# Vector-engine ordering around the residual and layer-norm buffers (res1, res2, x1) in the pipelined attention and FFN kernel

A Trainium2 kernel in raw Bass, reviewed for correctness before it was run.

## The reference

~~~python
import numpy as np
import jax
import jax.numpy as jnp
def _softmax(x, axis=-1):
    return jax.nn.softmax(x, axis=axis)
def _gelu(x):
    return jax.nn.gelu(x, approximate=True)
def _silu(x):
    return jax.nn.silu(x)
def _sigmoid(x):
    return jax.nn.sigmoid(x)
def _layernorm(x, axis=-1, eps=1e-05):
    m = jnp.mean(x, axis=axis, keepdims=True)
    v = jnp.var(x, axis=axis, keepdims=True)
    return (x - m) / jnp.sqrt(v + eps)
def _scatter_add(tgt, idx, src, axis=0):
    return tgt.at[idx].add(src)
def _segment_sum(src, seg, n):
    return jax.ops.segment_sum(src, seg, n)
kernel_name = 'mk_seq_postln_d1_jaxref_r8_f4a712'
def setup_inputs(seed: int=0):
    np.random.seed(seed)
    _w = jnp.asarray
    def _L0_attn_setup():
        import jax, jax.numpy as jnp
        import numpy as np
        B, T, DM = (2, 256, 128)
        DH = 128
        NH = DM // DH
        ROTARY_BASE = 10000.0
        def fractional_rope(x, base):
            dh = x.shape[-1]
            rot, skip = jnp.split(x, 2, axis=-1)
            width = rot.shape[-1]
            half = width // 2
            t = rot.shape[-2]
            positions = jnp.arange(t)[:, None]
            dims = jnp.arange(half)
            ang_freqs = jnp.power(base, -dims / half)[None, :]
            radians = positions * ang_freqs
            cos = jnp.cos(radians).astype(x.dtype)
            sin = jnp.sin(radians).astype(x.dtype)
            even, odd = jnp.split(rot, 2, axis=-1)
            r_even = even * cos - odd * sin
            r_odd = even * sin + odd * cos
            return jnp.concatenate([r_even, r_odd, skip], axis=-1)
        key = jax.random.key(seed)
        ks = jax.random.split(key, 5)
        scale = (1.0 / DM) ** 0.5
        x = jax.random.normal(ks[0], (B, T, DM), dtype=jnp.float32)
        wq = jax.random.normal(ks[1], (NH, DM, DH), dtype=jnp.float32) * scale
        wk = jax.random.normal(ks[2], (NH, DM, DH), dtype=jnp.float32) * scale
        wv = jax.random.normal(ks[3], (NH, DM, DH), dtype=jnp.float32) * scale
        wo = jax.random.normal(ks[4], (NH * DH, DM), dtype=jnp.float32) * (1.0 / (NH * DH)) ** 0.5
        return {'x': x, 'wq': wq, 'wk': wk, 'wv': wv, 'wo': wo}
    _L0_attn_in = _L0_attn_setup()
    def _L0_ffn_setup():
        import jax, jax.numpy as jnp
        import numpy as np
        def _binarize(w):
            alpha = jax.lax.stop_gradient(jnp.mean(jnp.abs(w), axis=1, keepdims=True))
            bw = alpha * jnp.sign(w)
            return w + jax.lax.stop_gradient(bw - w)
        key = jax.random.key(seed)
        k1, k2, k3, k4, k5 = jax.random.split(key, 5)
        D, H = (128, 512)
        x = jax.random.normal(k1, (64, 196, D), dtype=jnp.float32)
        w1 = jax.random.normal(k2, (H, D), dtype=jnp.float32) * 0.02
        b1 = jax.random.normal(k3, (H,), dtype=jnp.float32) * 0.02
        w2 = jax.random.normal(k4, (D, H), dtype=jnp.float32) * 0.02
        b2 = jax.random.normal(k5, (D,), dtype=jnp.float32) * 0.02
        return {'x': x, 'w1': w1, 'b1': b1, 'w2': w2, 'b2': b2}
    _L0_ffn_in = _L0_ffn_setup()
    _d = {'L0_attn_x': _L0_attn_in['x'], 'L0_attn_wq': _L0_attn_in['wq'], 'L0_attn_wk': _L0_attn_in['wk'], 'L0_attn_wv': _L0_attn_in['wv'], 'L0_attn_wo': _L0_attn_in['wo'], 'L0_ffn_w1': _L0_ffn_in['w1'], 'L0_ffn_b1': _L0_ffn_in['b1'], 'L0_ffn_w2': _L0_ffn_in['w2'], 'L0_ffn_b2': _L0_ffn_in['b2']}
    _x0 = _d['L0_attn_x']
    _d['L0_attn_x'] = jax.random.normal(jax.random.fold_in(jax.random.key(seed), 1), (8, 1024, 128), dtype=_x0.dtype)
    del _x0
    return _d
def reference(L0_attn_x, L0_attn_wq, L0_attn_wk, L0_attn_wv, L0_attn_wo, L0_ffn_w1, L0_ffn_b1, L0_ffn_w2, L0_ffn_b2):
    def _L0_attn_ref(x, wq, wk, wv, wo):
        import jax, jax.numpy as jnp
        import numpy as np
        B, T, DM = (2, 256, 128)
        DH = 128
        NH = DM // DH
        ROTARY_BASE = 10000.0
        def fractional_rope(x, base):
            dh = x.shape[-1]
            rot, skip = jnp.split(x, 2, axis=-1)
            width = rot.shape[-1]
            half = width // 2
            t = rot.shape[-2]
            positions = jnp.arange(t)[:, None]
            dims = jnp.arange(half)
            ang_freqs = jnp.power(base, -dims / half)[None, :]
            radians = positions * ang_freqs
            cos = jnp.cos(radians).astype(x.dtype)
            sin = jnp.sin(radians).astype(x.dtype)
            even, odd = jnp.split(rot, 2, axis=-1)
            r_even = even * cos - odd * sin
            r_odd = even * sin + odd * cos
            return jnp.concatenate([r_even, r_odd, skip], axis=-1)
        b, t, dm = x.shape
        q = jnp.einsum('btd,hdk->bhtk', x, wq)
        k = jnp.einsum('btd,hdk->bhtk', x, wk)
        v = jnp.einsum('btd,hdk->bhtk', x, wv)
        q = fractional_rope(q, ROTARY_BASE)
        k = fractional_rope(k, ROTARY_BASE)
        inv_sqrt_dh = DH ** (-0.5)
        q = q * inv_sqrt_dh
        k = k * inv_sqrt_dh
        s = jnp.einsum('bhik,bhjk->bhij', q, k)
        i = jnp.arange(t)[:, None]
        j = jnp.arange(t)[None, :]
        mask = jnp.less(i, j).astype(s.dtype)
        s = s - 1e+30 * mask
        p = jax.nn.softmax(s, axis=-1)
        o = jnp.einsum('bhij,bhjv->bihv', p, v)
        o = jnp.reshape(o, (b, t, NH * DH))
        return jnp.einsum('bto,od->btd', o, wo)
    def _L0_ffn_ref(x, w1, b1, w2, b2):
        import jax, jax.numpy as jnp
        import numpy as np
        def _binarize(w):
            alpha = jax.lax.stop_gradient(jnp.mean(jnp.abs(w), axis=1, keepdims=True))
            bw = alpha * jnp.sign(w)
            return w + jax.lax.stop_gradient(bw - w)
        bw1 = _binarize(w1)
        h = jnp.einsum('bsd,hd->bsh', x, bw1) + b1
        h = jax.nn.gelu(h, approximate=False)
        bw2 = _binarize(w2)
        out = jnp.einsum('bsh,dh->bsd', h, bw2) + b2
        return out
    x = L0_attn_x
    x = _layernorm(x + _L0_attn_ref(x, L0_attn_wq, L0_attn_wk, L0_attn_wv, L0_attn_wo), axis=-1)
    x = _layernorm(x + _L0_ffn_ref(x, L0_ffn_w1, L0_ffn_b1, L0_ffn_w2, L0_ffn_b2), axis=-1)
    return x
_drawn_inputs = setup_inputs
def setup_inputs(seed=0):
    import zlib
    import numpy as np
    out = dict(_drawn_inputs(seed))
    spreads = {}
    factors = {'L0_attn_wq': 6.157, 'L0_attn_wk': 6.087, 'L0_ffn_b1': 8.0, 'L0_ffn_b2': 2.786}
    for name, (base, spread) in spreads.items():
        noise = np.random.default_rng([zlib.crc32(name.encode()), seed]).standard_normal(out[name].shape)
        drawn = base * np.exp(spread * noise) if base else spread * noise
        out[name] = jnp.asarray(drawn.astype(out[name].dtype))
    for name, factor in factors.items():
        out[name] = (out[name] * factor).astype(out[name].dtype)
    return out
~~~

## The kernel before

This version failed with a data race:

~~~text
RaceCondition: Single-core race (core 0)
WRITE(x1) without proper synchronization with prior op READ(x1) which is DVE instruction #116, but this WRITE is only synchronized with DVE instructions through #115.
Prior Instruction I-2195 : DVE TensorTensor wait:S[s_yT]>=1 out=[dt.float32@res2_set:[[1024, 128], [1, 512]]] in=[dt.float32@turn0_set:[[512, 128], [1, 512]], dt.float32@x1_set:[[1024, 128], [1, 512]]] op=AluOpType.add  update:S[s_res2]++1
Current Instruction I-2199 : DVE TensorScalarPtr wait:S[s_ln1]>=18 out=[dt.float32@x1_set:[[1024, 128], [1, 128]]] in=[dt.float32@res1_set:[[1024, 128], [1, 128]], dt.float32@ln1_set+16:[[72, 128], [1, 1]], dt.float32@ln1_set+64:[[72, 128], [1, 1]]] op0=AluOpType.subtract reverse0=False op1=AluOpType.mult reverse1=False apply_transpose=False is_tensor_scalar_addr=False is_scalar_tensor_tensor=False is_tensor_tensor_scan=False negate_second_output=False 
~~~

~~~python
import numpy as np
import concourse.bass as bass
from concourse import mybir
from contextlib import ExitStack
F32 = mybir.dt.float32
F32R = mybir.dt.float32r
BF16 = mybir.dt.bfloat16
ALU = mybir.AluOpType
ACT = mybir.ActivationFunctionType
AX = mybir.AxisListType
LN_EPS = 1e-5
MASKED = -1e30
def attention_ffn_kernel(nc, x, wq, wk, wv, wo, w1, b1, w2, b2, cos_t, sin_t, out):
    B, T, D = x.shape
    H = w1.shape[0]
    P = 128
    NT = T // P
    NF = H // P
    BANK = 512
    TG = BANK // P
    NG = NT // TG
    ROT = D // 2
    HALF = ROT // 2
    ROW = [P * (r * (r + 1) // 2) for r in range(NT + 1)]
    KEYS = [TG * (g + 1) for g in range(NG)]
    NPT = sum(KEYS)
    LN_STEPS = 9
    MEAN, RSTD = 2, 8
    ctx = ExitStack()
    with ctx:
        def sb(name, shape, dt=F32):
            return ctx.enter_context(nc.sbuf_tensor(name, shape, dt))
        def sem(name):
            return ctx.enter_context(nc.semaphore(name))
        ident = sb("ident", [P, P])
        ident_bf = sb("ident_bf", [P, P], BF16)
        mask_bf = sb("mask_bf", [P, P], BF16)
        minus_half = sb("minus_half", [P, NT])
        halves_c = sb("halves_c", [P, 2, NT])
        inv_d_c = sb("inv_d_c", [P, NT])
        eps_c = sb("eps_c", [P, NT])
        cos_sb = sb("cos_sb", [P, NT, 2, ROT])
        sin_sb = sb("sin_sb", [P, NT, 2, ROT])
        wqk = sb("wqk", [P, 2 * D])
        wqk_hi = sb("wqk_hi", [P, 2 * D], F32R)
        wqk_lo = sb("wqk_lo", [P, 2 * D], F32R)
        wv_sb = sb("wv_sb", [P, D])
        wvT = sb("wvT", [P, D])
        wo_sb = sb("wo_sb", [P, D])
        wvo = sb("wvo", [P, D])
        w1_sb = sb("w1_sb", [P, NF, D])
        w2_sb = sb("w2_sb", [P, H])
        neg1 = sb("neg1", [P, NF, D])
        neg2 = sb("neg2", [P, H])
        sgn1 = sb("sgn1", [P, NF, D])
        sgn2 = sb("sgn2", [P, H])
        sgn1T = sb("sgn1T", [P, NF, P], F32R)
        sgn2T = sb("sgn2T", [P, NF, D], F32R)
        sum1 = sb("sum1", [P, NF])
        sum2 = sb("sum2", [P, 1])
        alpha1 = sb("alpha1", [P, NF])
        alpha2 = sb("alpha2", [P, 1])
        b1_sb = sb("b1_sb", [P, NF])
        b2_sb = sb("b2_sb", [P, 1])
        xq = sb("xq", [P, NT, D])
        xT_hi = sb("xT_hi", [P, T], F32R)
        xT_lo = sb("xT_lo", [P, T], F32R)
        rot_cos = sb("rot_cos", [P, NT * 2, ROT])
        rot_sin = sb("rot_sin", [P, NT * 2, ROT])
        qk_tok = sb("qk_tok", [P, NT * 2, D])
        qkT_hi = sb("qkT_hi", [P, 2, T], F32R)
        qkT_lo = sb("qkT_lo", [P, 2, T], F32R)
        xa = sb("xa", [P, NT, D])
        negmax = sb("negmax", [P, NT])
        rowsum = sb("rowsum", [P, NT])
        rinv = sb("rinv", [P, NT])
        prob = sb("prob", [P, ROW[NT]])
        probT = [sb(f"probT{g}", [P, KEYS[g], BANK]) for g in range(NG)]
        pxT = sb("pxT", [P, NG, BANK])
        res1 = sb("res1", [P, NT, D])
        stat1 = sb("stat1", [P, NT, 6])
        ln1 = sb("ln1", [P, LN_STEPS, NT])
        x1 = sb("x1", [P, NT, D])
        x1T_hi = sb("x1T_hi", [P, T], F32R)
        x1T_lo = sb("x1T_lo", [P, T], F32R)
        hid = sb("hid", [P, NF, T])
        hid_hi = sb("hid_hi", [P, NF, T], F32R)
        hid_lo = sb("hid_lo", [P, NF, T], F32R)
        yT = sb("yT", [P, T])
        res2 = sb("res2", [P, NT, D])
        stat2 = sb("stat2", [P, NT, 6])
        ln2 = sb("ln2", [P, LN_STEPS, NT])
        y_out = sb("y_out", [P, NT, D])
        wide = [ctx.enter_context(nc.psum_tensor(f"wide{i}", [P, 2 * BANK], F32)) for i in range(2)]
        turn = [ctx.enter_context(nc.psum_tensor(f"turn{i}", [P, BANK], F32)) for i in range(2)]
        acc = [ctx.enter_context(nc.psum_tensor(f"acc{i}", [P, BANK], F32)) for i in range(2)]
        s_wqk_in, s_w_in = sem("s_wqk_in"), sem("s_w_in")
        s_xq_in, s_xa_in, s_stored = sem("s_xq_in"), sem("s_xa_in"), sem("s_stored")
        s_const, s_prep, s_prep_pe, s_prep_dve, s_weights = (
            sem("s_const"), sem("s_prep"), sem("s_prep_pe"), sem("s_prep_dve"), sem("s_weights"))
        s_xT, s_qk, s_qkT = sem("s_xT"), sem("s_qk"), sem("s_qkT")
        s_score, s_probT, s_px, s_proj = sem("s_score"), sem("s_probT"), sem("s_px"), sem("s_proj")
        s_x1T, s_up, s_down, s_yT = sem("s_x1T"), sem("s_up"), sem("s_down"), sem("s_yT")
        s_xT_hi, s_skip, s_qkT_hi = sem("s_xT_hi"), sem("s_skip"), sem("s_qkT_hi")
        s_exp, s_probT_out, s_px_out = sem("s_exp"), sem("s_probT_out"), sem("s_px_out")
        s_x1T_hi, s_gelu, s_y_out = sem("s_x1T_hi"), sem("s_gelu"), sem("s_y_out")
        s_xT_lo, s_rot_mul, s_qkT_lo = sem("s_xT_lo"), sem("s_rot_mul"), sem("s_qkT_lo")
        s_max, s_rinv, s_res1, s_stat1, s_x1 = sem("s_max"), sem("s_rinv"), sem("s_res1"), sem("s_stat1"), sem("s_x1")
        s_x1T_lo, s_hid_hi, s_res2, s_stat2, s_y = sem("s_x1T_lo"), sem("s_hid_hi"), sem("s_res2"), sem("s_stat2"), sem("s_y")
        s_rot_add, s_hid_lo, s_ln1, s_ln2 = sem("s_rot_add"), sem("s_hid_lo"), sem("s_ln1"), sem("s_ln2")
        def at(per, c, k):
            return per * c[0] + (per * c[1] + k)
        def run_steps(eng, step):
            for b in (-1, 0, 1):
                step(b)
            with eng.Fori(2, B - 1) as b:
                step(b)
            for b in (B - 1, B, B + 1):
                step(b)
        def stages(b):
            if not isinstance(b, int):
                return True, True, True, True
            return -1 <= b < B - 1, 0 <= b < B, 1 <= b <= B, 2 <= b <= B + 1
        block = ctx.enter_context(nc.Block())
        @block.sync
        def _(sp):
            sp.dma_start(xq[:, :, :], x[0].rearrange("(n p) d -> p n d", p=P)).then_inc(s_xq_in, 16)
            sp.dma_start(wqk[:, 0:D], wq[0]).then_inc(s_wqk_in, 16)
            sp.dma_start(wqk[:, D:2 * D], wk[0]).then_inc(s_wqk_in, 16)
            for j in range(2):
                sp.dma_start(cos_sb[:, :, j, :], cos_t.rearrange("(n p) d -> p n d", p=P)).then_inc(s_w_in, 16)
                sp.dma_start(sin_sb[:, :, j, :], sin_t.rearrange("(n p) d -> p n d", p=P)).then_inc(s_w_in, 16)
            sp.dma_start(wv_sb[:, :], wv[0]).then_inc(s_w_in, 16)
            sp.dma_start(wo_sb[:, :], wo).then_inc(s_w_in, 16)
            sp.dma_start(w1_sb[:, :, :], w1.rearrange("(p f) d -> p f d", f=NF)).then_inc(s_w_in, 16)
            sp.dma_start(w2_sb[:, :], w2).then_inc(s_w_in, 16)
            sp.dma_start(b1_sb[:, :], b1.rearrange("(p f) -> p f", f=NF)).then_inc(s_w_in, 16)
            sp.dma_start(b2_sb[:, :], b2.rearrange("(p a) -> p a", a=1)).then_inc(s_w_in, 16)
            def step(b):
                has_q, has_a, _, has_o = stages(b)
                if has_a:
                    if not (isinstance(b, int) and b == 0):
                        sp.wait_ge(s_res1, at(NT, (b, 0), 0))
                    sp.dma_start(xa[:, :, :], x[b].rearrange("(n p) d -> p n d", p=P)).then_inc(s_xa_in, 16)
                if has_q and has_a:
                    sp.wait_ge(s_xT, at(NG, (b, 0), NG))
                    sp.dma_start(xq[:, :, :], x[b + 1].rearrange("(n p) d -> p n d", p=P)).then_inc(s_xq_in, 16)
                if has_o:
                    sp.wait_ge(s_y, at(1, (b, -2), 1))
                    sp.dma_start(out[b - 2].rearrange("(n p) d -> p n d", p=P), y_out[:, :, :]).then_inc(s_stored, 16)
            run_steps(sp, step)
            sp.wait_ge(s_stored, 16 * B)
        @block.gpsimd
        def _(pool):
            pool.memset(ident[:, :], 0.0).then_inc(s_const, 1)
            pool.memset(ident_bf[:, :], 0.0).then_inc(s_const, 1)
            pool.memset(mask_bf[:, :], 0.0).then_inc(s_const, 1)
            for c, value in ((minus_half[:, :], -0.5), (halves_c[:, :, :], 0.5), (inv_d_c[:, :], 1.0 / D),
                             (eps_c[:, :], LN_EPS)):
                pool.memset(c, value).then_inc(s_const, 1)
            pool.wait_ge(s_const, 7)
            for m in (ident, ident_bf):
                pool.affine_select(out=m[:, :], in_=m[:, :], compare_op=ALU.not_equal, fill=1.0,
                                   base=0, pattern=[[-1, P]], channel_multiplier=1).then_inc(s_const, 1)
            pool.affine_select(out=mask_bf[:, :], in_=mask_bf[:, :], compare_op=ALU.is_ge, fill=MASKED,
                               base=0, pattern=[[-1, P]], channel_multiplier=1).then_inc(s_const, 1)
            def norm_factors(stat, ln, done, c):
                def after(n):
                    pool.wait_ge(done, at(LN_STEPS, c, n))
                mean_e, m2_e, mean_o, m2_o = (stat[:, :, j] for j in (1, 2, 4, 5))
                total, diff, mean, half, m2, part, half2, var, rstd = (ln[:, j, :] for j in range(LN_STEPS))
                pool.tensor_tensor(total, mean_e, mean_o, ALU.add).then_inc(done, 1)
                pool.tensor_tensor(diff, mean_e, mean_o, ALU.subtract).then_inc(done, 1)
                pool.tensor_tensor(m2, m2_e, m2_o, ALU.add).then_inc(done, 1)
                after(2)
                pool.tensor_tensor(ln[:, 2:4, :], ln[:, 0:2, :], halves_c[:, :, :], ALU.mult).then_inc(done, 1)
                after(3)
                pool.tensor_tensor(part, m2, inv_d_c[:, :], ALU.mult).then_inc(done, 1)
                after(4)
                pool.tensor_tensor(half2, half, half, ALU.mult).then_inc(done, 1)
                after(6)
                pool.tensor_tensor(var, part, half2, ALU.add).then_inc(done, 1)
                after(7)
                pool.tensor_tensor(var, var, eps_c[:, :], ALU.add).then_inc(done, 1)
                after(8)
                pool.tensor_tensor(rstd, var, minus_half[:, :], ALU.pow).then_inc(done, 1)
            def step(b):
                has_q, has_a, has_f, has_o = stages(b)
                q, a, f, o = (b, 1), (b, 0), (b, -1), (b, -2)
                if has_o:
                    pool.wait_ge(s_stat2, at(1, o, 1))
                    norm_factors(stat2, ln2, s_ln2, o)
                if has_f:
                    for j in range(NF):
                        pool.wait_ge(s_hid_hi, at(NF, f, j + 1))
                        pool.tensor_tensor(hid_lo[:, j, :], hid[:, j, :], hid_hi[:, j, :].bitcast(F32),
                                           ALU.subtract).then_inc(s_hid_lo, 1)
                if has_q:
                    for h in range(NG):
                        rows = slice(2 * TG * h, 2 * TG * (h + 1))
                        pool.wait_ge(s_rot_mul, at(NG, q, h + 1))
                        pool.tensor_tensor(qk_tok[:, rows, 0:ROT], rot_cos[:, rows, :], rot_sin[:, rows, :],
                                           ALU.add).then_inc(s_rot_add, 1)
                if has_a:
                    pool.wait_ge(s_stat1, at(1, a, 1))
                    norm_factors(stat1, ln1, s_ln1, a)
            run_steps(pool, step)
        def slot_of_probT(g, j):
            return sum(KEYS[:g]) + j
        @block.tensor
        def _(pe):
            pe.wait_ge(s_const, 10)
            pe.wait_ge(s_w_in, 16 * 10)
            pe.transpose(acc[0][:, 0:P], wv_sb[:, :], ident[:, :]).then_inc(s_prep_pe, 1)
            pe.wait_ge(s_prep, 1)
            for f in range(NF):
                ins = pe.transpose(turn[0][:, f * P:(f + 1) * P], sgn1[:, f, :], ident[:, :])
            ins.then_inc(s_prep_pe, 1)
            pe.wait_ge(s_prep, 2)
            for f in range(NF):
                ins = pe.transpose(turn[1][:, f * P:(f + 1) * P], sgn2[:, :].rearrange("d (p f) -> d f p", f=NF)[:, f, :], ident[:, :])
            ins.then_inc(s_prep_pe, 1)
            pe.wait_ge(s_prep, 3)
            pe.matmul(acc[1][:, 0:D], wvT[:, :], wo_sb[:, :], start=True, stop=True).then_inc(s_prep_pe, 1)
            pe.wait_ge(s_weights, 1)
            def step(b):
                has_q, has_a, has_f, _ = stages(b)
                q, a, f, o = (b, 1), (b, 0), (b, -1), (b, -2)
                first = isinstance(b, int) and b <= 1
                def scores(r):
                    n = 1 if r < TG else 2
                    if r in (0, TG):
                        pe.wait_ge(s_qkT_hi, at(2 * NG, a, 2 * n))
                        pe.wait_ge(s_qkT_lo, at(2 * NG, a, 2 * n))
                    if r >= 2:
                        pe.wait_ge(s_exp, at(NT, a, r - 1))
                    me = slice(r * P, (r + 1) * P)
                    parts = [(qkT_hi, qkT_hi), (qkT_hi, qkT_lo), (qkT_lo, qkT_hi)]
                    for lo in range(0, (r + 1) * P, BANK):
                        hi = min(lo + BANK, (r + 1) * P)
                        diagonal = hi == (r + 1) * P
                        for n, (qp, kp) in enumerate(parts):
                            ins = pe.matmul(wide[r % 2][:, lo:hi], qp[:, 0, me], kp[:, 1, lo:hi],
                                            start=n == 0, stop=n == 2 and not diagonal)
                        if diagonal:
                            ins = pe.matmul(wide[r % 2][:, hi - P:hi], ident_bf[:, :], mask_bf[:, :],
                                            start=False, stop=True)
                    ins.then_inc(s_score, 1)
                def turn_x1(h):
                    pe.wait_ge(s_x1, at(NG, f, h + 1))
                    if not first:
                        pe.wait_ge(s_res2, at(NG, o, h + 1))
                    for t in range(TG):
                        ins = pe.transpose(turn[h][:, t * P:(t + 1) * P], x1[:, TG * h + t, :], ident[:, :])
                    ins.then_inc(s_x1T, 1)
                def turn_prob(g, j):
                    u = slot_of_probT(g, j)
                    pe.wait_ge(s_exp, at(NT, a, TG * (g + 1)))
                    if u in (0, 1):
                        if has_f:
                            pe.wait_ge(s_x1T_lo, at(NG, f, u + 1))
                    elif g == 1 and j < 2 and has_q:
                        pe.wait_ge(s_xT_lo, at(NG, q, j + 1))
                    else:
                        pe.wait_ge(s_probT_out, at(NPT, a, u - 1))
                    for i in range(max(j, TG * g), TG * (g + 1)):
                        c = i - TG * g
                        ins = pe.transpose(turn[j % 2][:, c * P:(c + 1) * P],
                                           prob[:, ROW[i] + j * P:ROW[i] + (j + 1) * P], ident[:, :])
                    ins.then_inc(s_probT, 1)
                def weigh(g, j):
                    if g == 0 and j == 0:
                        pe.wait_ge(s_xa_in, at(16, a, 16))
                    pe.wait_ge(s_probT_out, at(NPT, a, slot_of_probT(g, j) + 1))
                    lo = max(j - TG * g, 0) * P
                    ins = pe.matmul(acc[g][:, lo:BANK], xa[:, j, :], probT[g][:, j, lo:BANK],
                                    start=j == 0, stop=j == KEYS[g] - 1)
                    if j == KEYS[g] - 1:
                        ins.then_inc(s_px, 1)
                def project_out(g):
                    pe.wait_ge(s_px_out, at(NG, a, g + 1))
                    for t in range(TG):
                        ins = pe.matmul(acc[g][:, t * D:(t + 1) * D], pxT[:, g, t * P:(t + 1) * P], wvo[:, :],
                                        start=True, stop=True)
                    ins.then_inc(s_proj, 1)
                def turn_x(h):
                    pe.wait_ge(s_xq_in, at(16, q, 16))
                    if has_a:
                        pe.wait_ge(s_probT_out, at(NPT, a, KEYS[0] - 1 + h))
                    for t in range(TG):
                        ins = pe.transpose(turn[h][:, t * P:(t + 1) * P], xq[:, TG * h + t, :], ident[:, :])
                    ins.then_inc(s_xT, 1)
                def up(j):
                    if j == 0:
                        pe.wait_ge(s_x1T_hi, at(NG, f, NG))
                        pe.wait_ge(s_x1T_lo, at(NG, f, NG))
                    if j >= 2:
                        pe.wait_ge(s_gelu, at(NF, f, j - 1))
                    elif has_a:
                        pe.wait_ge(s_exp, at(NT, a, NT - 1 + j))
                    for h in range(NG):
                        cols = slice(h * BANK, (h + 1) * BANK)
                        pe.matmul(wide[j % 2][:, cols], sgn1T[:, j, :], x1T_hi[:, cols], start=True, stop=False)
                        ins = pe.matmul(wide[j % 2][:, cols], sgn1T[:, j, :], x1T_lo[:, cols], start=False, stop=True)
                    ins.then_inc(s_up, 1)
                def project_qk(h):
                    pe.wait_ge(s_xT_hi, at(NG, q, h + 1))
                    pe.wait_ge(s_xT_lo, at(NG, q, h + 1))
                    if has_f:
                        pe.wait_ge(s_gelu, at(NF, f, 3 + h))
                    for t in range(TG):
                        me = slice((TG * h + t) * P, (TG * h + t + 1) * P)
                        cols = slice(t * 2 * D, (t + 1) * 2 * D)
                        pe.matmul(wide[h][:, cols], xT_hi[:, me], wqk_hi[:, :], start=True, stop=False)
                        pe.matmul(wide[h][:, cols], xT_hi[:, me], wqk_lo[:, :], start=False, stop=False)
                        ins = pe.matmul(wide[h][:, cols], xT_lo[:, me], wqk_hi[:, :], start=False, stop=True)
                    ins.then_inc(s_qk, 1)
                def down(j):
                    pe.wait_ge(s_hid_hi, at(NF, f, j + 1))
                    pe.wait_ge(s_hid_lo, at(NF, f, j + 1))
                    for h in range(NG):
                        if j == 0 and has_a:
                            pe.wait_ge(s_res1, at(NT, a, TG * (h + 1)))
                        cols = slice(h * BANK, (h + 1) * BANK)
                        pe.matmul(acc[h][:, :], sgn2T[:, j, :], hid_hi[:, j, cols], start=j == 0, stop=False)
                        ins = pe.matmul(acc[h][:, :], sgn2T[:, j, :], hid_lo[:, j, cols], start=False, stop=j == NF - 1)
                        if j == NF - 1:
                            ins.then_inc(s_down, 1)
                def turn_qk(n):
                    h = n // 2
                    pe.wait_ge(s_rot_add, at(NG, q, h + 1))
                    pe.wait_ge(s_skip, at(NG, q, h + 1))
                    if n >= 2:
                        pe.wait_ge(s_qkT_lo, at(2 * NG, q, n - 1))
                    elif has_a:
                        pe.wait_ge(s_probT_out, at(NPT, a, NPT - 1 + n))
                    for t in range(TG):
                        ins = pe.transpose(turn[n % 2][:, t * P:(t + 1) * P],
                                           qk_tok[:, 2 * (TG * h + t) + n % 2, :], ident[:, :])
                    ins.then_inc(s_qkT, 1)
                def turn_y(h):
                    pe.wait_ge(s_y_out, at(NG, f, h + 1))
                    if has_q:
                        pe.wait_ge(s_qkT_lo, at(2 * NG, q, 3 + h))
                    elif has_a:
                        pe.wait_ge(s_probT_out, at(NPT, a, NPT - 1 + h))
                    for t in range(TG):
                        me = slice((TG * h + t) * P, (TG * h + t + 1) * P)
                        ins = pe.transpose(turn[h][:, t * P:(t + 1) * P], yT[:, me], ident[:, :])
                    ins.then_inc(s_yT, 1)
                if has_a:
                    for r in range(6):
                        scores(r)
                if has_f:
                    turn_x1(0)
                    turn_x1(1)
                if has_a:
                    turn_prob(0, 0)
                    turn_prob(0, 1)
                    scores(6)
                    turn_prob(0, 2)
                    turn_prob(0, 3)
                    scores(7)
                    for j in range(KEYS[0]):
                        weigh(0, j)
                if has_q:
                    turn_x(0)
                    turn_x(1)
                if has_f:
                    up(0)
                if has_a:
                    for j in range(4):
                        turn_prob(1, j)
                if has_f:
                    up(1)
                if has_a:
                    for j in range(4, 8):
                        turn_prob(1, j)
                    for j in range(4):
                        weigh(1, j)
                if has_f:
                    up(2)
                if has_a:
                    for j in range(4, 8):
                        weigh(1, j)
                if has_f:
                    up(3)
                if has_a:
                    project_out(0)
                if has_q:
                    project_qk(0)
                if has_a:
                    project_out(1)
                if has_q:
                    project_qk(1)
                if has_f:
                    for j in range(3):
                        down(j)
                if has_q:
                    turn_qk(0)
                    turn_qk(1)
                if has_f:
                    down(3)
                if has_q:
                    turn_qk(2)
                    turn_qk(3)
                if has_f:
                    turn_y(0)
                    turn_y(1)
            run_steps(pe, step)
        @block.scalar
        def _(act):
            def step(b):
                has_q, has_a, has_f, _ = stages(b)
                q, a, f = (b, 1), (b, 0), (b, -1)
                def exponentials(r):
                    if r == 0 and not (isinstance(b, int) and b == 0):
                        act.wait_ge(s_rinv, at(1, a, 0))
                    act.wait_ge(s_max, at(NT, a, r + 1))
                    act.activation(prob[:, ROW[r]:ROW[r + 1]], wide[r % 2][:, 0:(r + 1) * P], ACT.Exp,
                                   bias=negmax[:, r:r + 1], accum_out=rowsum[:, r:r + 1]).then_inc(s_exp, 1)
                def probT_out(g, j):
                    act.wait_ge(s_probT, at(NPT, a, slot_of_probT(g, j) + 1))
                    lo = max(j - TG * g, 0) * P
                    act.activation(probT[g][:, j, lo:BANK], turn[j % 2][:, lo:BANK], ACT.Copy).then_inc(s_probT_out, 1)
                def high_part(dst, src, ready, per, c, k, done):
                    act.wait_ge(ready, at(per, c, k))
                    act.activation(dst, src, ACT.Copy).then_inc(done, 1)
                def gelu(j):
                    act.wait_ge(s_up, at(NF, f, j + 1))
                    act.activation(hid[:, j, :], wide[j % 2][:, :], ACT.Gelu, bias=b1_sb[:, j:j + 1],
                                   scale=alpha1[:, j:j + 1]).then_inc(s_gelu, 1)
                def px_out(g):
                    act.wait_ge(s_px, at(NG, a, g + 1))
                    act.activation(pxT[:, g, :], acc[g][:, :], ACT.Copy).then_inc(s_px_out, 1)
                def halves(h):
                    return slice(h * BANK, (h + 1) * BANK)
                if has_a:
                    for r in range(6):
                        exponentials(r)
                if has_f:
                    for h in range(NG):
                        high_part(x1T_hi[:, halves(h)], turn[h][:, :], s_x1T, NG, f, h + 1, s_x1T_hi)
                if has_a:
                    probT_out(0, 0)
                    probT_out(0, 1)
                    exponentials(6)
                    probT_out(0, 2)
                    probT_out(0, 3)
                    exponentials(7)
                    px_out(0)
                if has_q:
                    for h in range(NG):
                        high_part(xT_hi[:, halves(h)], turn[h][:, :], s_xT, NG, q, h + 1, s_xT_hi)
                if has_f:
                    if isinstance(b, int) and b == 1:
                        act.wait_ge(s_weights, 1)
                    gelu(0)
                if has_a:
                    for j in range(4):
                        probT_out(1, j)
                if has_f:
                    gelu(1)
                if has_a:
                    for j in range(4, 8):
                        probT_out(1, j)
                if has_f:
                    gelu(2)
                if has_a:
                    px_out(1)
                if has_f:
                    gelu(3)
                if has_q:
                    for h in range(NG):
                        act.wait_ge(s_rot_mul, at(NG, q, h + 1))
                        act.activation(qk_tok[:, 2 * TG * h:2 * TG * (h + 1), ROT:D],
                                       wide[h][:, :].rearrange("p (n d) -> p n d", d=D)[:, :, ROT:D],
                                       ACT.Copy).then_inc(s_skip, 1)
                    for n in range(2):
                        high_part(qkT_hi[:, n % 2, halves(n // 2)], turn[n % 2][:, :], s_qkT, 2 * NG, q, n + 1, s_qkT_hi)
                if has_f:
                    for h in range(NG):
                        act.wait_ge(s_down, at(NG, f, h + 1))
                        act.activation(yT[:, halves(h)], acc[h][:, :], ACT.Identity, bias=b2_sb[:, 0:1],
                                       scale=alpha2[:, 0:1]).then_inc(s_y_out, 1)
                if has_q:
                    for n in range(2, 4):
                        high_part(qkT_hi[:, n % 2, halves(n // 2)], turn[n % 2][:, :], s_qkT, 2 * NG, q, n + 1, s_qkT_hi)
            run_steps(act, step)
        @block.vector
        def _(dve):
            dve.wait_ge(s_wqk_in, 32)
            dve.tensor_scalar(wqk[:, 0:D], wqk[:, 0:D], 1.0 / D, None, ALU.mult).then_inc(s_prep_dve, 1)
            dve.wait_ge(s_prep_dve, 1)
            dve.tensor_copy(wqk_hi[:, :], wqk[:, :]).then_inc(s_prep_dve, 1)
            dve.wait_ge(s_prep_dve, 2)
            dve.tensor_tensor(wqk_lo[:, :], wqk[:, :], wqk_hi[:, :].bitcast(F32), ALU.subtract).then_inc(s_prep_dve, 1)
            dve.wait_ge(s_w_in, 16 * 10)
            dve.tensor_scalar(neg1[:, :, :], w1_sb[:, :, :], 0.0, None, ALU.is_lt).then_inc(s_prep_dve, 1)
            dve.tensor_scalar(neg2[:, :], w2_sb[:, :], 0.0, None, ALU.is_lt).then_inc(s_prep_dve, 1)
            dve.wait_ge(s_prep_dve, 5)
            dve.scalar_tensor_tensor(sgn1[:, :, :], w1_sb[:, :, :], 0.0, neg1[:, :, :], ALU.is_gt, ALU.subtract).then_inc(s_prep, 1)
            dve.scalar_tensor_tensor(sgn2[:, :], w2_sb[:, :], 0.0, neg2[:, :], ALU.is_gt, ALU.subtract).then_inc(s_prep, 1)
            dve.wait_ge(s_prep_pe, 1)
            dve.tensor_copy(wvT[:, :], acc[0][:, 0:P]).then_inc(s_prep, 1)
            dve.tensor_reduce(sum1[:, :], w1_sb[:, :, :], axis=AX.X, op=ALU.add, apply_absolute_value=True).then_inc(s_prep_dve, 1)
            dve.tensor_reduce(sum2[:, :], w2_sb[:, :], axis=AX.X, op=ALU.add, apply_absolute_value=True).then_inc(s_prep_dve, 1)
            dve.wait_ge(s_prep_dve, 7)
            dve.tensor_scalar(alpha1[:, :], sum1[:, :], 1.0 / D, None, ALU.mult)
            dve.tensor_scalar(alpha2[:, :], sum2[:, :], 1.0 / H, None, ALU.mult)
            dve.wait_ge(s_prep_pe, 2)
            dve.tensor_copy(sgn1T[:, :, :].rearrange("p f m -> p (f m)"), turn[0][:, :])
            dve.wait_ge(s_prep_pe, 3)
            dve.tensor_copy(sgn2T[:, :, :].rearrange("p f m -> p (f m)"), turn[1][:, :])
            dve.wait_ge(s_prep_pe, 4)
            dve.tensor_copy(wvo[:, :], acc[1][:, 0:D]).then_inc(s_weights, 1)
            def step(b):
                has_q, has_a, has_f, has_o = stages(b)
                q, a, f, o = (b, 1), (b, 0), (b, -1), (b, -2)
                def halves(h):
                    return slice(h * BANK, (h + 1) * BANK)
                def row_max(r):
                    dve.wait_ge(s_score, at(NT, a, r + 1))
                    dve.tensor_reduce(negmax[:, r:r + 1], wide[r % 2][:, 0:(r + 1) * P], axis=AX.X, op=ALU.max,
                                      negate=True).then_inc(s_max, 1)
                def low_part(dst, src, high, ready, per, c, k, done):
                    dve.wait_ge(ready, at(per, c, k))
                    dve.tensor_tensor(dst, src, high.bitcast(F32), ALU.subtract).then_inc(done, 1)
                def hidden_high(j):
                    dve.wait_ge(s_gelu, at(NF, f, j + 1))
                    dve.tensor_copy(hid_hi[:, j, :], hid[:, j, :]).then_inc(s_hid_hi, 1)
                def rotate(h):
                    rows = slice(2 * TG * h, 2 * TG * (h + 1))
                    pairs = wide[h][:, :].rearrange("p (n d) -> p n d", d=D)
                    cos_h = cos_sb[:, :, :, :].rearrange("p n j d -> p (n j) d")[:, rows, :]
                    sin_h = sin_sb[:, :, :, :].rearrange("p n j d -> p (n j) d")[:, rows, :]
                    dve.wait_ge(s_qk, at(NG, q, h + 1))
                    dve.tensor_tensor(rot_cos[:, rows, :], pairs[:, :, 0:ROT], cos_h, ALU.mult)
                    dve.tensor_tensor(rot_sin[:, rows, 0:HALF], pairs[:, :, HALF:ROT], sin_h[:, :, 0:HALF], ALU.mult)
                    dve.tensor_tensor(rot_sin[:, rows, HALF:ROT], pairs[:, :, 0:HALF], sin_h[:, :, HALF:ROT],
                                      ALU.mult).then_inc(s_rot_mul, 1)
                def residual1(g):
                    dve.wait_ge(s_proj, at(NG, a, g + 1))
                    for t in range(TG * g, TG * (g + 1)):
                        c = t - TG * g
                        dve.scalar_tensor_tensor(res1[:, t, :], acc[g][:, c * D:(c + 1) * D], rinv[:, t:t + 1],
                                                 xa[:, t, :], ALU.mult, ALU.add).then_inc(s_res1, 1)
                def residual2(h):
                    dve.wait_ge(s_yT, at(NG, f, h + 1))
                    dve.tensor_tensor(res2[:, TG * h:TG * (h + 1), :],
                                      turn[h][:, :].rearrange("p (n d) -> p n d", d=D),
                                      x1[:, TG * h:TG * (h + 1), :], ALU.add).then_inc(s_res2, 1)
                def statistics(res, stat, ready, per, c, done):
                    dve.wait_ge(ready, at(per, c, per))
                    for t in range(NT):
                        ins = dve.bn_stats(stat[:, t, :], res[:, t, :])
                    ins.then_inc(done, 1)
                def normalize(dst, res, ln, t):
                    return dve.tensor_scalar(dst[:, t, :], res[:, t, :], ln[:, MEAN, t:t + 1],
                                             ln[:, RSTD, t:t + 1], ALU.subtract, ALU.mult)
                if has_a:
                    for r in range(6):
                        row_max(r)
                if has_f:
                    for h in range(NG):
                        low_part(x1T_lo[:, halves(h)], turn[h][:, :], x1T_hi[:, halves(h)], s_x1T_hi, NG, f, h + 1, s_x1T_lo)
                if has_a:
                    row_max(6)
                    row_max(7)
                if has_o:
                    dve.wait_ge(s_ln2, at(LN_STEPS, o, LN_STEPS))
                    if not (isinstance(b, int) and b == 2):
                        dve.wait_ge(s_stored, at(16, o, 0))
                    for t in range(NT):
                        ins = normalize(y_out, res2, ln2, t)
                    ins.then_inc(s_y, 1)
                if has_q:
                    for h in range(NG):
                        low_part(xT_lo[:, halves(h)], turn[h][:, :], xT_hi[:, halves(h)], s_xT_hi, NG, q, h + 1, s_xT_lo)
                if has_a:
                    dve.wait_ge(s_exp, at(NT, a, NT))
                    dve.reciprocal(rinv[:, :], rowsum[:, :]).then_inc(s_rinv, 1)
                if has_f:
                    for j in range(3):
                        hidden_high(j)
                if has_a:
                    dve.wait_ge(s_rinv, at(1, a, 1))
                    residual1(0)
                if has_f:
                    hidden_high(3)
                if has_q:
                    rotate(0)
                if has_a:
                    residual1(1)
                if has_q:
                    rotate(1)
                if has_a:
                    statistics(res1, stat1, s_res1, NT, a, s_stat1)
                if has_q:
                    for n in range(4):
                        h, j = n // 2, n % 2
                        low_part(qkT_lo[:, j, halves(h)], turn[j][:, :], qkT_hi[:, j, halves(h)],
                                 s_qkT_hi, 2 * NG, q, n + 1, s_qkT_lo)
                if has_f:
                    residual2(0)
                    residual2(1)
                if has_a:
                    dve.wait_ge(s_ln1, at(LN_STEPS, a, LN_STEPS))
                    for h in range(NG):
                        for t in range(TG * h, TG * (h + 1)):
                            ins = normalize(x1, res1, ln1, t)
                        ins.then_inc(s_x1, 1)
                if has_f:
                    statistics(res2, stat2, s_res2, NG, f, s_stat2)
            run_steps(dve, step)
def rotation_tables(T, D, base=10000.0):
    half = D // 4
    freqs = np.power(np.float32(base), -np.arange(half, dtype=np.float32) / np.float32(half), dtype=np.float32)
    radians = np.arange(T, dtype=np.float32)[:, None] * freqs[None, :]
    cos, sin = np.cos(radians), np.sin(radians)
    return (np.concatenate([cos, cos], axis=1).astype(np.float32),
            np.concatenate([-sin, sin], axis=1).astype(np.float32))
_INS = ['L0_attn_x', 'L0_attn_wq', 'L0_attn_wk', 'L0_attn_wv', 'L0_attn_wo',
        'L0_ffn_w1', 'L0_ffn_b1', 'L0_ffn_w2', 'L0_ffn_b2']
def kernel(**inputs):
    import concourse.bacc as _bacc
    from concourse.bass_utils import run_bass_kernel_spmd as _run
    nc = _bacc.Bacc("TRN2", target_bir_lowering=False, num_devices=1)
    given = {name: np.ascontiguousarray(inputs[name]) for name in _INS}
    given["cos"], given["sin"] = rotation_tables(given['L0_attn_x'].shape[1], given['L0_attn_x'].shape[2])
    arrays, args = {}, []
    for name, a in given.items():
        arrays[f"in_{name}_dram"] = a
        args.append(nc.dram_tensor(f"in_{name}_dram", a.shape, mybir.dt.from_np(a.dtype), kind="ExternalInput").ap())
    shape = given['L0_attn_x'].shape
    args.append(nc.dram_tensor("out_0_dram", shape, F32, kind="ExternalOutput").ap())
    attention_ffn_kernel(nc, *args)
    r = _run(nc, [arrays], core_ids=[0])
    return r.results[0]["out_0_dram"]
~~~

## The change

The kernel runs a four-stage software pipeline over eight batches with hand-placed semaphores. The earlier version overwrote `x1` with the next batch while the Vector engine's own `residual2` read was not known to be finished. This edit makes the Vector engine wait on its own completion counts before it reuses `res1`, `res2` and `x1`. The arithmetic and the other four engines' streams are unchanged.

~~~diff
--- before.py
+++ after.py
@@ -540,14 +540,18 @@
                     dve.tensor_tensor(rot_sin[:, rows, HALF:ROT], pairs[:, :, 0:HALF], sin_h[:, :, HALF:ROT],
                                       ALU.mult).then_inc(s_rot_mul, 1)
                 def residual1(g):
                     dve.wait_ge(s_proj, at(NG, a, g + 1))
+                    if g == 0 and has_f:
+                        dve.wait_ge(s_x1, at(NG, f, NG))
                     for t in range(TG * g, TG * (g + 1)):
                         c = t - TG * g
                         dve.scalar_tensor_tensor(res1[:, t, :], acc[g][:, c * D:(c + 1) * D], rinv[:, t:t + 1],
                                                  xa[:, t, :], ALU.mult, ALU.add).then_inc(s_res1, 1)
                 def residual2(h):
                     dve.wait_ge(s_yT, at(NG, f, h + 1))
+                    if h == 0 and has_o:
+                        dve.wait_ge(s_y, at(1, o, 1))
                     dve.tensor_tensor(res2[:, TG * h:TG * (h + 1), :],
                                       turn[h][:, :].rearrange("p (n d) -> p n d", d=D),
                                       x1[:, TG * h:TG * (h + 1), :], ALU.add).then_inc(s_res2, 1)
                 def statistics(res, stat, ready, per, c, done):
@@ -605,8 +609,10 @@
                     residual2(0)
                     residual2(1)
                 if has_a:
                     dve.wait_ge(s_ln1, at(LN_STEPS, a, LN_STEPS))
+                    if has_f:
+                        dve.wait_ge(s_res2, at(NG, f, NG))
                     for h in range(NG):
                         for t in range(TG * h, TG * (h + 1)):
                             ins = normalize(x1, res1, ln1, t)
                         ins.then_inc(s_x1, 1)
~~~

## The check

The check is the build for the chip, then a run in the instruction-level simulator with its race detector on. The run must end, and the outputs must be finite and agree with the reference within bounds. The ways it can end:

A. it passes
B. a data race: two accesses to the same memory (SBUF, PSUM or DRAM) that nothing orders, a PSUM bank conflict among them
C. a semaphore race: a wait that different increments can meet, or an increment or clear that is not ordered with a wait and can change what the wait sees
D. deadlock or hang: instructions wait on each other for ever, whether the build finds the cycle, the simulator stops, or the run times out
E. NaN or inf turns up in an output or on the way
F. wrong values: finite, but they differ from the reference by more than the check allows
G. a read of memory that was never written or still holds another tile's data, or an access out of bounds
H. the build refuses the kernel: no space, an operand or instruction that the hardware rules do not allow, or a check of the builder such as low-precision accumulation
I. the chip stops the program with an error

## The review, before the run

The reported race shows that the detector demands a wait or an explicit drain even between two Vector instructions. It also shows that the detector follows order transitively through other engines: "through #115" comes from the `s_yT` and `s_qkT_lo` chain. The old run stopped in step b=1, so what remains unproven is the end of that step, the `Fori(2, B - 1)` loop (b=2..6), and b=7, 8, 9.

**The three new waits**
- `x1`: `dve.wait_ge(s_res2, at(NG, f, NG))` asks for 2b. `residual2(0)` and `residual2(1)` of batch b-1 have brought it to exactly 2b earlier in the same stream. This covers both halves and closes the reported pair. The PE read in `turn_x1` is ordered through `s_x1T` and `s_x1T_hi`.
- `res2`: `s_y` must reach b-1. The `y_out` normalize of batch b-2 in the same step supplies it; at b=2 that is 1. The `bn_stats` reads are covered by `s_stat2`, the pool, and then `s_ln2`.
- `res1`: `s_x1` must reach 2b, supplied in step b-1. The `x1T` chain already implied this order, so the wait is redundant and harmless.
- All three wait on increments earlier in Vector program order, made by the Vector engine alone. They add no cycle and no ambiguous increment.

**Other Vector reuse**
- `rinv`: `residual1` reads it, and `statistics(res1)` waits for all eight `s_res1` increments before the next reciprocal.
- `negmax`: the wait on `s_exp` for all NT rows before the reciprocal orders the ACT readers.
- `stat1`, `stat2`: the pool readers finish before `s_ln1` and `s_ln2`, which the Vector engine waits on before rewriting.
- `hid_hi`: `residual2` waits on `s_yT`, which follows every `down`, which follows `s_hid_lo`.
- `rot_cos`, `rot_sin`: ordered by `s_rot_add`, `s_qkT` and `s_qkT_hi`.
- `y_out`: `s_stored >= 16(b-2)` means stores through batch b-3 are done, and no later store has been issued. The wait for 0 at b=2 is trivial.

**Pool and ACT**
- `ln2` is rewritten after `s_stat2`, which comes later in Vector order than the normalize that read it. `ln1` follows the same pattern.
- `hid_lo` is rewritten after `s_stat2`, which implies that the old `down` matmuls finished.
- `hid`: ACT waited on `s_down`, and PE had waited on `s_hid_lo`.
- `prob`, `probT`, `pxT`, `yT`: ordered through `s_probT`, `s_px`, `s_max` and PE order.

**PSUM: eight banks, all used**
- `turn[h]` passes from `turn_y` to `turn_x1` under `s_res2(o, h+1)`. It passes to `turn_x` under `s_probT_out` 3+h, to `turn_prob(1, j)` under `s_xT_lo`, and to `turn_qk` under 11+n.
- `wide`: `up` waits for `s_exp` 7 and 8, and `project_qk` for `s_gelu` 3 and 4. At b=8 there is no attention wait, but `down(3)` of b=7 already implies `s_gelu` 4.
- `acc`: `down` waits for `s_res1` 4 and 8, and `turn_y` waits for `s_y_out` before the next `weigh`.
- ACT and Vector reads of one bank are serialized by `s_max`, `s_rot_mul` and the `_hi` semaphores. No second accumulation group opens inside a live one.

**Deadlock.** In step b, SP issues the `xa` and `xq` loads before the store of b-2. The Vector wait on `s_stored` needs only stores from step b-1. The ACT, PE and pool orders within a step advance without a cycle, and b=8 and b=9 drop the waits whose producers are absent.

**Numerics**
- The q scale is 1/128, an exact power of two.
- The rotary tables match the even/odd split.
- `wvo` equals wv·wo, and the hidden index p*4+f is consistent across `w1`, `b1` and `w2`.
- The variance is (m2_e + m2_o)/128 + (diff/2)².
- The FP32R operands other than `sgn1T` and `sgn2T` are split into high and low parts.
- The transposed blocks of `probT` that are read are exactly those written.

**Least trusted place:** the first trips with `has_o`, where `res2`, `ln2`, `stat2` and `y_out` are reused under register-valued waits that no earlier run reached. The counts work out there. The final values were also never compared in the earlier run.

A 86%, B 6%, C 1%, D 1%, E 1%, F 3%, G 1%, H 1%, I 0%.

Forecast: A

## The result

The version passed the check.

## Why

**x1, the place that failed before.** The old report pairs the `residual2(0)` read of `x1` with the first normalize of the next batch. Its wait is `S[s_ln1]>=18`, which is 9·1+9, so the trip is b=1.

At that point `s_yT` leads back, through `turn_y` and `s_qkT_lo`, only to Vector work ahead of `residual2`. `s_ln1` leads back to `bn_stats`, which also precedes `residual2`. `residual2` raises `s_res2`, but nothing that the normalize waited on, directly or through other engines, followed those increments.

The line `dve.wait_ge(s_res2, at(NG, f, NG))` asks for 2b, and batches 0 to b-1 have given exactly 2b. The two versions differ only by three waits, and the reported race is gone.

Asking for one less would leave rows 4 to 7 of `x1` open to the second half of the normalize. Placing the wait above `residual2(0)` would make the Vector engine wait for its own later increment and hang. Both variants are not run.

**res1.** `dve.wait_ge(s_x1, at(NG, f, NG))` adds no order. The same step's `low_part` into `x1T_lo` already waits on `s_x1T_hi`, which follows `s_x1T` and `s_x1`. The old run supports this: its b=1 `residual1` writes stand earlier in Vector order than the reported write, and the report does not name them.

**res2.** `dve.wait_ge(s_y, at(1, o, 1))` asks for b-1, which the `y_out` normalize earlier in the same step supplies. An older chain appears to cover it as well. `s_yT` follows `down(3)`, which needs `s_hid_hi` from `hidden_high(3)`, and that comes after the `y_out` normalize.

This chain holds if an increment vouches for earlier Vector instructions too. The message's "through #115" reads that way. `rotate` relies on it as well, since its first two products carry no increment. A run with the `s_y` wait left out is not run.

**y_out.** `dve.wait_ge(s_stored, at(16, o, 0))` asks for 16(b-2), which is every store through batch b-3. The store of b-2 cannot start before `s_y` reaches b-1, so no later DMA can help fill that count. Asking for 16 more would deadlock. In code order the Vector wait stands before its `s_y` increment, and SP's wait on `s_y` stands before its store. The Vector engine would wait for SP's store while SP waited for `s_y`.

**Loop trips.** The register trips are b=2 to 6, followed by 7, 8 and 9. Each new wait's target grows per batch by the number of increments its semaphore gets per batch, and no clear occurs in the code. At b=8 `has_a` is false, so `x1` is not rewritten.

**Numbers.** The arithmetic is untouched by the change. The old run ended before any comparison, so this pass is the first evidence for the rotary tables, the split FP32R operands and the variance formula together. It does not test each of them separately.

**Not settled.** No run shows which of the two other waits could be removed, nor how much margin the values have against the bounds.

## On a chip

No chip run is shown, so behaviour there is open. The Trainium skill's page "ScalarE: Activation LUTs" says the hardware's exp is a table fit measured up to 165 ULP off, so the error of `ACT.Exp` and `ACT.Gelu` on silicon is not settled by this pass. The PSUM hand-offs rest on the semaphores in the code and on the simulator's detector.

## The review in hindsight

The forecast was right. The deciding step was to read the old report for what the detector accepts: a wait or an explicit drain is needed even between two Vector instructions, and order may pass through other engines. The review then counted `at(NG, f, NG)` as 2b against the increments of batches 0 to b-1. It also checked that all three new waits look back in Vector program order, which closes the deadlock question for those waits.

One small omission is real. It called the `res1` wait redundant but did not apply the same test to `res2`. Its own line on `hid_hi`, "`residual2` waits on `s_yT`, which follows every `down`", nearly gives the chain. `down(3)` needs `hidden_high(3)`, which stands after the `y_out` normalize in every step that has both. Seeing this would have suggested that only the `x1` wait adds a needed order, and would have lowered the doubt about `res2` on the first trips with an output stage. The forecast was not affected.

## What to carry to other kernels

When one engine reads a buffer and later overwrites it, find a semaphore that the read itself, or a later compute instruction of that engine, raises on completion and that the write waits on, directly or through other engines, or put an explicit drain between the two. An increment on a nop, or on a DMA that the engine issues, does not by itself vouch for the read. A wait whose chain ends just before the read proves nothing about it, as the old report shows. When such a wait is added, check that its increments stand earlier in the same stream and count them for the first trip, a general trip and the drain trips. A run that stopped at a first race says nothing about later trips or final values.
